# A change to a kernel

A Trainium2 kernel in Tile. Each change is traced through the code before it is run; then its result is given, and at the end why.

## The inputs

From the reference program:

~~~python
kernel_name = 'mk_macaron_d1_jaxref_r4_d3e0fe'
_drawn_inputs = setup_inputs
def setup_inputs(seed: int=0):
    np.random.seed(seed)
    _w = jnp.asarray
    def _L0_attn_setup():
        import jax, jax.numpy as jnp
        import numpy as np
        B_SZ, T, D_IN, H = (8, 256, 256, 256)
        key = jax.random.key(seed)
        ks = jax.random.split(key, 9)
        lim_u = 1.0 / np.sqrt(D_IN)
        return {'x': jax.random.normal(ks[0], (B_SZ, T, D_IN), dtype=jnp.float32), 'W_u': jax.random.uniform(ks[1], (H, D_IN), jnp.float32, -lim_u, lim_u), 'b_u': jax.random.uniform(ks[2], (H,), jnp.float32, -lim_u, lim_u), 'W_g': jax.random.uniform(ks[3], (H, D_IN), jnp.float32, -lim_u, lim_u), 'b_g': jax.random.uniform(ks[4], (H,), jnp.float32, -lim_u, lim_u), 'A': jnp.eye(H, dtype=jnp.float32) * 0.6, 'Bm': jax.random.normal(ks[5], (H, H), dtype=jnp.float32), 'Cm': jax.random.normal(ks[6], (H, H), dtype=jnp.float32), 'D': jax.random.normal(ks[7], (H,), dtype=jnp.float32)}
    _L0_attn_in = _L0_attn_setup()
    def _L0_ffn_setup():
        import math
        import jax, jax.numpy as jnp
        from jax import lax
        import numpy as np
        E = 16
        K = 2
        CF = 1.25
        key = jax.random.key(seed)
        k0, k1, k2, k3, k4 = jax.random.split(key, 5)
        B, S, D, H = (2, 512, 256, 256)
        scale = 0.02
        return {'x': jax.random.normal(k0, (B, S, D), dtype=jnp.float32), 'router_w': jax.random.normal(k1, (D, E), dtype=jnp.float32) * scale, 'gate_w': jax.random.normal(k2, (E, D, H), dtype=jnp.float32) * scale, 'up_w': jax.random.normal(k3, (E, D, H), dtype=jnp.float32) * scale, 'down_w': jax.random.normal(k4, (E, H, D), dtype=jnp.float32) * scale}
    _L0_ffn_in = _L0_ffn_setup()
    _d = {'L0_attn_x': _L0_attn_in['x'], 'L0_attn_W_u': _L0_attn_in['W_u'], 'L0_attn_b_u': _L0_attn_in['b_u'], 'L0_attn_W_g': _L0_attn_in['W_g'], 'L0_attn_b_g': _L0_attn_in['b_g'], 'L0_attn_A': _L0_attn_in['A'], 'L0_attn_Bm': _L0_attn_in['Bm'], 'L0_attn_Cm': _L0_attn_in['Cm'], 'L0_attn_D': _L0_attn_in['D'], 'L0_ffn_router_w': _L0_ffn_in['router_w'], 'L0_ffn_gate_w': _L0_ffn_in['gate_w'], 'L0_ffn_up_w': _L0_ffn_in['up_w'], 'L0_ffn_down_w': _L0_ffn_in['down_w']}
    _x0 = _d['L0_attn_x']
    _d['L0_attn_x'] = jax.random.normal(jax.random.fold_in(jax.random.key(seed), 1), (4, 2048, 256), dtype=_x0.dtype)
    del _x0
    return _d
def setup_inputs(seed=0):
    import zlib
    import numpy as np
    out = dict(_drawn_inputs(seed))
    spreads = {}
    factors = {'L0_attn_b_g': 3.414,
     'L0_attn_D': 3.651,
     'L0_ffn_router_w': 8.0,
     'L0_ffn_gate_w': 8.0,
     'L0_ffn_up_w': 8.0,
     'L0_ffn_down_w': 8.0}
    for name, (base, spread) in spreads.items():
        noise = np.random.default_rng([zlib.crc32(name.encode()), seed]).standard_normal(out[name].shape)
        drawn = base * np.exp(spread * noise) if base else spread * noise
        out[name] = jnp.asarray(drawn.astype(out[name].dtype))
    for name, factor in factors.items():
        out[name] = (out[name] * factor).astype(out[name].dtype)
    return out
~~~

## The kernel

This version passes the check below.

~~~python
from contextlib import ExitStack, nullcontext
import concourse.bass as bass
import concourse.tile as tile
from concourse import mybir
from concourse._compat import with_exitstack
from concourse.masks import make_identity, make_upper_triangular
F32 = mybir.dt.float32
I32 = mybir.dt.int32
AF = mybir.ActivationFunctionType
ALU = mybir.AluOpType
AX = mybir.AxisListType
PSUM = bass.MemoryType.PSUM
DRAM = bass.MemoryType.DRAM
P = 128
D = 256
KC = D // P
E = 16
K = 2
NTOK = 8192
GT = 8
NG = NTOK // (GT * P)
NT = NTOK // P
CAPACITY = 1280
REGION = NTOK + P
NB = (NTOK * K + E * (P - 1)) // P
PER_GROUP = GT * K
LAST = NB - (PER_GROUP * NG - (E - 1))
EPS = 1e-5
AHEAD = 5
C_TOK, C_EXP, C_W = D, D + 1, D + 3
ROW = D + 8
BATCH = 4
T = NTOK // BATCH
L = 32
NC = T // L
NS = BATCH * NC
SUB = 512
def over_last(ap, n):
    return ap.unsqueeze(len(ap.shape)).to_broadcast([*ap.shape, n])
def over_first(ap, n):
    return ap.unsqueeze(1).to_broadcast([ap.shape[0], n, *ap.shape[1:]])
def window(g):
    first = max(0, PER_GROUP * g - (E - 1))
    return first, (NB if g == NG else PER_GROUP * (g + 1) - (E - 1))
def only_after(tc, group, ins, after):
    for a in after:
        tc.add_manual_dep(
            ins,
            a.name,
            mybir.DependencyInfo(mybir.DependencyClass.Sync, mybir.DependencyReason.DATA),
            reason="rows in common",
        )
    tc.declare_no_dep(ins, group=group, keep=list(after), reason="no rows in common")
    tc.add_to_no_dep_group(group, ins)
@with_exitstack
def macaron_kernel(ctx: ExitStack, tc: tile.TileContext, t: dict, out: bass.AP):
    nc = tc.nc
    const = ctx.enter_context(tc.tile_pool(name="const", bufs=1))
    dram = ctx.enter_context(tc.tile_pool(name="dram", bufs=1, space=DRAM))
    def by_group(rows):
        return rows.rearrange("(g j p) d -> g p j d", j=GT, p=P)
    x_in = by_group(t["x"].flatten_outer_dims())
    out_v = by_group(out.flatten_outer_dims())
    ident = const.tile([P, P], F32, name="ident")
    make_identity(nc, ident)
    before = const.tile([P, P], F32, name="before")
    make_upper_triangular(nc, before, val=1.0, diag=False)
    ones = const.tile([P, P], F32, name="ones")
    nc.vector.memset(ones, 1.0)
    rev = const.tile([P, E], F32, name="rev")
    padio = const.tile([P, E], F32, name="padio")
    blk = const.tile([P, NB + 1], F32, name="blk")
    spare = const.tile([P, 1], F32, name="spare")
    dummy = const.tile([P, 1], I32, name="dummy")
    tri = const.tile([P, E, E], F32, name="tri")
    nc.gpsimd.iota(dummy, pattern=[[0, 1]], base=E * REGION, channel_multiplier=1)
    tok = const.tile([P, NT], F32, name="tok")
    with tc.tile_pool(name="count", bufs=1) as cp:
        for dst, step, base, by_p in (
            (rev, -1, E, 0),
            (padio, REGION, 0, 1),
            (blk, 1, 0, 0),
            (spare, 0, K * NTOK, 1),
            (tok, K * P, 0, K),
        ):
            i = cp.tile(list(dst.shape), I32, name="i")
            nc.gpsimd.iota(i, pattern=[[step, dst.shape[1]]], base=base, channel_multiplier=by_p)
            nc.vector.tensor_copy(dst, i)
        up = cp.tile([P, E], F32, name="up")
        nc.vector.tensor_scalar(up, rev, -1.0, float(E), ALU.mult, ALU.add)
        nc.vector.tensor_tensor(tri, over_first(up, E), over_last(up, E), ALU.is_le)
    pad = const.tile([P, ROW], F32, name="pad")
    nc.vector.memset(pad, 0.0)
    nc.vector.memset(pad[:, C_EXP : C_EXP + K], -1.0)
    nc.vector.tensor_copy(pad[:, C_TOK : C_TOK + 1], spare)
    rw = const.tile([P, KC, E], F32, name="rw")
    nc.scalar.dma_start(rw, t["router_w"].rearrange("(k p) e -> p k e", p=P))
    def load_experts(pool):
        w_gu = pool.tile([P, E, KC, 2, D], F32, name="w_gu")
        w_dn = pool.tile([P, E, KC, D], F32, name="w_dn")
        for e in range(0, E, 4):
            s = slice(e, e + 4)
            for n, w in enumerate(("gate_w", "up_w")):
                nc.sync.dma_start(
                    w_gu[:, s, :, n, :].rearrange("p e k h -> p (e k) h"),
                    t[w][s].rearrange("e (k p) h -> p (e k) h", p=P),
                )
            nc.sync.dma_start(
                w_dn[:, s].rearrange("p e k h -> p (e k) h"),
                t["down_w"][s].rearrange("e (k p) h -> p (e k) h", p=P),
            )
        return w_gu, w_dn
    in_order = {mybir.EngineType.PE, mybir.EngineType.Activation, mybir.EngineType.DVE}
    def tile_stats(pool, mv, xt, j):
        st = pool.tile([P, nc.vector.BN_STATS_DIM], F32, name="st")
        nc.vector.bn_stats(st, xt[:, j, :])
        nc.vector.bn_aggr(mv[:, j, :], st)
    def norm_stats(pool, xt):
        mv = pool.tile([P, GT, 2], F32, name="mv")
        for j in range(GT):
            tile_stats(pool, mv, xt, j)
        return mv, norm_scale(pool, mv)
    def norm_scale(pool, mv):
        ve = pool.tile([P, GT], F32, name="ve")
        nc.vector.tensor_scalar_add(ve, mv[:, :, 1], EPS)
        r = pool.tile([P, GT], F32, name="r")
        ri = r.bitcast(I32)
        nc.vector.tensor_single_scalar(ri, ve.bitcast(I32), 1, ALU.logical_shift_right)
        nc.vector.tensor_scalar(ri, ri, -1.0, float(0x5F3759DF), ALU.mult, ALU.add)
        for _ in range(3):
            q = pool.tile([P, GT], F32, name="q")
            nc.vector.scalar_tensor_tensor(q, r, -0.5, r, ALU.mult, ALU.mult)
            nc.vector.tensor_tensor(q, q, ve, ALU.mult)
            rn = pool.tile([P, GT], F32, name="rn")
            nc.vector.scalar_tensor_tensor(rn, q, 1.5, r, ALU.add, ALU.mult)
            r = rn
        return r
    def normalize(dst, src, mv, r, j):
        nc.vector.tensor_scalar(dst, src, mv[:, j, 0:1], r[:, j : j + 1], ALU.subtract, ALU.mult)
    class Half:
        def __init__(self, f):
            self.f = f
            self.x_disp = dram.tile([E * REGION + P, ROW], F32, name=f"x_disp{f}")
            self.puts = []
            self.scatters = [[] for _ in range(NG + 1)]
            self.y_disp = dram.tile([K * NTOK + LAST * P, D], F32, name=f"y_disp{f}")
            self.whole, self.front, self.back = ExitStack(), ExitStack(), ExitStack()
            self.one = self.whole.enter_context(tc.tile_pool(name=f"fone{f}", bufs=1))
            enter = self.front.enter_context
            self.sm = enter(tc.tile_pool(name=f"fsm{f}", bufs=2))
            self.xn = enter(tc.tile_pool(name=f"fxn{f}", bufs=2))
            self.xt = enter(tc.tile_pool(name=f"fxt{f}", bufs=3))
            self.ps_t = enter(tc.tile_pool(name=f"fpt{f}", bufs=1 if f == 1 else 2, space=PSUM))
            self.ps_r = enter(tc.tile_pool(name=f"fpr{f}", bufs=1, space=PSUM))
            self.ps = self.xep = self.wp = None
            self.fe = self.one.tile([P, NB + 1], F32, name="fe")
            self.fr = self.one.tile([P, NB + 1], F32, name="fr")
            nc.vector.memset(self.fe, 0.0)
            nc.vector.memset(self.fr, 0.0)
            self.full = self.one.tile([P, E], F32, name="full0")
            nc.vector.memset(self.full, 0.0)
            self.cum = None
            self.n = None
            self.b = 0
            self.loads, self.maps = [], []
            self.xes, self.xts, self.wts, self.hs, self.hts, self.es = {}, {}, {}, {}, {}, {}
            self.scatter(dummy, pad, 0)
        def scatter(self, idx, src, g):
            i = nc.gpsimd.indirect_dma_start(
                out=self.x_disp[:, :],
                out_offset=bass.IndirectOffsetOnAxis(ap=idx, axis=0),
                in_=src,
                in_offset=None,
            ).ins
            only_after(tc, f"rows{self.f}", i, [])
            self.scatters[g].append(i)
        def group(self, g, xt):
            sm = self.sm
            mv = sm.tile([P, GT, 2], F32, name="mv")
            for j in range(GT):
                tile_stats(sm, mv, xt, j)
                if j % 2:
                    yield
            r = norm_scale(sm, mv)
            xn = self.xn.tile([P, GT, ROW], F32, name="xn")
            lg = self.ps_r.tile([P, GT, E], F32, name="lg")
            nc.vector.memset(xn[:, :, C_W + K :], 0.0)
            nc.vector.tensor_copy(xn[:, :, C_TOK], tok[:, g * GT : (g + 1) * GT])
            yield
            xj = {}
            for i in range(GT + 2):
                if i < GT:
                    normalize(xn[:, i, 0:D], xt[:, i, :], mv, r, i)
                if 1 <= i <= GT:
                    j = i - 1
                    pt = self.ps_t.tile([P, KC, P], F32, name="pt")
                    for k in range(KC):
                        nc.tensor.transpose(pt[:, k, :], xn[:, j, k * P : (k + 1) * P], ident)
                    xj[j] = self.xt.tile([P, KC, P], F32, name="xt")
                    nc.scalar.copy(xj[j], pt)
                if i >= 2:
                    j = i - 2
                    for k in range(KC):
                        nc.tensor.matmul(
                            lg[:, j, :],
                            lhsT=xj[j][:, k, :],
                            rhs=rw[:, k, :],
                            start=k == 0,
                            stop=k == KC - 1,
                        )
                yield
            top = sm.tile([P, GT, K], F32, name="top")
            sel = sm.tile([P, GT, K], F32, name="sel")
            oh = sm.tile([P, GT, K, E], F32, name="oh")
            rest = lg
            for k in range(K):
                nc.vector.tensor_reduce(top[:, :, k], rest, AX.X, ALU.max)
                eq = sm.tile([P, GT, E], F32, name="eq")
                nc.vector.tensor_tensor(eq, rest, over_last(top[:, :, k], E), ALU.is_equal)
                nc.vector.tensor_tensor(eq, eq, over_first(rev, GT), ALU.mult)
                nc.vector.tensor_reduce(sel[:, :, k], eq, AX.X, ALU.max)
                nc.vector.tensor_tensor(
                    oh[:, :, k, :], over_first(rev, GT), over_last(sel[:, :, k], E), ALU.is_equal
                )
                if k < K - 1:
                    rest = sm.tile([P, GT, E], F32, name="rest")
                    nc.vector.scalar_tensor_tensor(
                        rest, oh[:, :, k, :], -1e30, lg, ALU.mult, ALU.add
                    )
                yield
            p = sm.tile([P, GT, E], F32, name="p")
            nc.vector.tensor_tensor(p, lg, over_last(top[:, :, 0], E), ALU.subtract)
            nc.scalar.activation(p, p, AF.Exp)
            rs = sm.tile([P, GT], F32, name="rs")
            nc.vector.tensor_reduce(rs, p, AX.X, ALU.add)
            nc.vector.reciprocal(rs, rs)
            pk = sm.tile([P, GT, K], F32, name="pk")
            nc.vector.tensor_tensor(pk, top, over_last(top[:, :, 0], K), ALU.subtract)
            nc.scalar.activation(pk, pk, AF.Exp)
            nc.vector.scalar_tensor_tensor(pk, pk, 0.5, over_last(rs, K), ALU.mult, ALU.mult)
            yield
            cum = sm.tile([P, GT + 1, K * E], F32, name="cum")
            if g == 0:
                nc.vector.memset(cum[:, 0, :], 0.0)
            else:
                nc.vector.tensor_copy(cum[:, 0, :], self.cum[:, GT, :])
            ohf = oh.rearrange("p j k e -> p j (k e)")
            for j in range(GT):
                nc.vector.tensor_tensor(cum[:, j + 1, :], cum[:, j, :], ohf[:, j, :], ALU.add)
            self.cum = cum
            yield
            pr = self.ps_r.tile([P, GT, K, E], F32, name="pr")
            prf = pr.rearrange("p j k e -> p (j k e)")
            nc.tensor.matmul(
                prf, lhsT=before, rhs=ohf.rearrange("p j s -> p (j s)"), start=True, stop=False
            )
            nc.tensor.matmul(
                prf,
                lhsT=ones,
                rhs=cum[:, 0:GT, :].rearrange("p j s -> p (j s)"),
                start=False,
                stop=True,
            )
            yield
            rk = sm.tile([P, GT, K, E], F32, name="rk")
            nc.scalar.copy(rk, pr)
            both = sm.tile([P, GT, E], F32, name="both")
            nc.vector.tensor_tensor(both, rk[:, :, 0, :], rk[:, :, 1, :], ALU.add)
            m = sm.tile([P, GT, K, E], F32, name="m")
            for k in range(K):
                nc.vector.tensor_tensor(m[:, :, k, :], oh[:, :, k, :], both, ALU.mult)
            yield
            pos = sm.tile([P, GT, K], F32, name="pos")
            nc.vector.tensor_reduce(pos, m, AX.X, ALU.add)
            nc.vector.tensor_tensor(rk, rk, oh, ALU.mult)
            mine = sm.tile([P, GT, K], F32, name="mine")
            nc.vector.tensor_reduce(mine, rk, AX.X, ALU.add)
            nc.vector.scalar_tensor_tensor(
                xn[:, :, C_W : C_W + K], mine, float(CAPACITY), pk, ALU.is_lt, ALU.mult
            )
            nc.vector.tensor_scalar(
                xn[:, :, C_EXP : C_EXP + K], sel, -1.0, float(E), ALU.mult, ALU.add
            )
            rowf = sm.tile([P, GT, K], F32, name="rowf")
            nc.vector.scalar_tensor_tensor(rowf, sel, -float(REGION), pos, ALU.mult, ALU.add)
            row = sm.tile([P, GT, K], I32, name="row")
            nc.vector.tensor_scalar_add(row, rowf, float(E * REGION))
            for j in range(GT):
                for k in range(K):
                    self.scatter(row[:, j, k : k + 1], xn[:, j, :], g)
                yield
            tot = self.ps_r.tile([P, K * E], F32, name="pr")
            nc.tensor.matmul(tot, lhsT=ones, rhs=cum[:, GT, :], start=True, stop=True)
            yield
            cnt = sm.tile([P, K, E], F32, name="cnt")
            nc.scalar.copy(cnt.rearrange("p k e -> p (k e)"), tot)
            n = sm.tile([P, E], F32, name="n")
            nc.vector.tensor_tensor(n, cnt[:, 0, :], cnt[:, 1, :], ALU.add)
            self.n = n
            ni = sm.tile([P, E], I32, name="ni")
            nc.vector.tensor_copy(ni, n)
            nc.vector.tensor_single_scalar(ni, ni, 7, ALU.logical_shift_right)
            full = sm.tile([P, E], F32, name="full")
            nc.vector.tensor_copy(full, ni)
            new = sm.tile([P, E], F32, name="new")
            nc.vector.tensor_tensor(new, full, self.full, ALU.subtract)
            yield
            self.list_blocks(g, self.full, new)
            self.full = full
            if g == NG - 1:
                yield
                self.end_groups()
            yield
            self.make_maps(g)
            if g == NG - 1:
                self.make_maps(NG)
            yield
        def list_blocks(self, g, old, new):
            sm = self.sm
            lo = max(0, PER_GROUP * g - (E - 1))
            hi = min(PER_GROUP * (g + 1), NB + 1) if g < NG else NB + 1
            w = hi - lo
            bs = blk[:, lo:hi]
            base = sm.tile([P, 1], F32, name="base")
            nc.vector.tensor_reduce(base, old, AX.X, ALU.add)
            tr = sm.tile([P, E, E], F32, name="tr")
            nc.vector.tensor_tensor(tr, tri, over_first(new, E), ALU.mult)
            end = sm.tile([P, E], F32, name="end")
            nc.vector.tensor_reduce(end, tr, AX.X, ALU.add)
            nc.vector.tensor_scalar(end, end, base[:, 0:1], None, ALU.add)
            q = sm.tile([P, E], F32, name="qb")
            nc.vector.tensor_tensor(q, old, new, ALU.add)
            nc.vector.tensor_tensor(q, q, end, ALU.subtract)
            dq = sm.tile([P, E], F32, name="dq")
            nc.vector.memset(dq[:, E - 1 : E], 0.0)
            nc.vector.tensor_tensor(dq[:, : E - 1], q[:, 1:], q[:, : E - 1], ALU.subtract)
            le = sm.tile([P, w, E], F32, name="le")
            nc.vector.tensor_tensor(le, over_first(end, w), over_last(bs, E), ALU.is_le)
            eb = sm.tile([P, w], F32, name="eb")
            nc.vector.tensor_reduce(eb, le, AX.X, ALU.add)
            nc.vector.tensor_tensor(le, le, over_first(dq, w), ALU.mult)
            mb = sm.tile([P, w], F32, name="mb")
            nc.vector.tensor_reduce(mb, le, AX.X, ALU.add)
            nc.vector.scalar_tensor_tensor(mb, mb, q[:, 0:1], bs, ALU.add, ALU.add)
            row = sm.tile([P, w], F32, name="rowb")
            nc.vector.tensor_scalar_mul(row, eb, float(REGION))
            nc.vector.scalar_tensor_tensor(row, mb, float(P), row, ALU.mult, ALU.add)
            ok = sm.tile([P, w], F32, name="ok")
            nc.vector.tensor_scalar(ok, bs, base[:, 0:1], None, ALU.is_ge)
            nc.vector.scalar_tensor_tensor(
                ok, eb, float(E) - 0.5, ok, ALU.is_lt, ALU.mult
            )
            for dst, src in ((self.fe, eb), (self.fr, row)):
                nc.vector.tensor_tensor(src, src, ok, ALU.mult)
                nc.vector.tensor_tensor(dst[:, lo:hi], dst[:, lo:hi], src, ALU.add)
            if g == NG:
                none = sm.tile([P, w], F32, name="none")
                nc.vector.tensor_scalar(
                    none, bs, end[:, E - 1 : E], float(E * REGION), ALU.is_ge, ALU.mult
                )
                nc.vector.tensor_tensor(
                    self.fr[:, lo:hi], self.fr[:, lo:hi], none, ALU.add
                )
        def end_groups(self):
            sm = self.sm
            padr = sm.tile([P, E], I32, name="padr")
            nc.vector.tensor_tensor(padr, self.n, padio, ALU.add)
            for e in range(E):
                self.scatter(padr[:, e : e + 1], pad, NG)
            new = sm.tile([P, E], F32, name="new")
            nc.vector.scalar_tensor_tensor(
                new, self.full, -float(P), self.n, ALU.mult, ALU.add
            )
            nc.vector.tensor_single_scalar(new, new, 0.5, ALU.is_ge)
            self.list_blocks(NG, self.full, new)
        def open_experts(self, w_gu, w_dn, alone):
            enter = self.back.enter_context
            f = self.f
            self.w_gu, self.w_dn = w_gu, w_dn
            self.xep = enter(tc.tile_pool(name=f"exe{f}", bufs=6))
            self.wp = enter(tc.tile_pool(name=f"ew{f}", bufs=3))
            self.ps = enter(tc.tile_pool(name=f"ep{f}", bufs=2, space=PSUM))
            self.ps_1 = enter(tc.tile_pool(name=f"eo{f}", bufs=2 if alone else 1, space=PSUM))
        def make_maps(self, g):
            lo, hi = window(g)
            emap = self.one.tile([1, hi - lo], I32, name=f"emap{g}")
            rmap = self.one.tile([1, hi - lo], I32, name=f"rmap{g}")
            eb = self.one.tile([P, hi - lo], F32, name=f"ebs{g}")
            nc.vector.tensor_copy(emap, self.fe[0:1, lo:hi])
            nc.vector.tensor_copy(rmap, self.fr[0:1, lo:hi])
            nc.vector.tensor_copy(eb, self.fe[:, lo:hi])
            for i in range(hi - lo):
                self.maps.append((emap[0:1, i : i + 1], rmap[0:1, i : i + 1], eb[:, i : i + 1], g))
        def load_block(self, b):
            _, rmap, _, g = self.maps[b]
            loads = self.loads
            with tc.issue_after(loads[-4]) if b >= 4 else nullcontext():
                row = nc.sync.value_load(rmap, min_val=0, max_val=E * REGION)
            xe = self.xep.tile([P, ROW], F32, name="xe")
            load = nc.sync.dma_start(xe, self.x_disp[bass.ds(row, P), :]).ins
            only_after(tc, f"rows{self.f}", load, sum(self.scatters[: g + 1], []))
            loads.append(load)
            self.xes[b] = xe
        def turn_block(self, b):
            xe = self.xes[b]
            pt = self.ps_1.tile([P, KC, P], F32, name="bt")
            for k in range(KC):
                nc.tensor.transpose(pt[:, k, :], xe[:, k * P : (k + 1) * P], ident)
            xt = self.wp.tile([P, KC, P], F32, name="xt")
            nc.scalar.copy(xt, pt)
            self.xts[b] = xt
        def weigh_block(self, b):
            xe, wp = self.xes.pop(b), self.wp
            _, _, eb, g = self.maps[b]
            wk = wp.tile([P, K], F32, name="wk")
            w = wp.tile([P, 1], F32, name="w", bufs=8)
            nc.vector.scalar_tensor_tensor(
                wk,
                xe[:, C_EXP : C_EXP + K],
                eb,
                xe[:, C_W : C_W + K],
                ALU.is_equal,
                ALU.mult,
                accum_out=w,
            )
            at = xe[:, C_TOK : C_TOK + 1]
            if g == NG:
                off = wp.tile([P, 1], F32, name="off")
                m = b - (NB - LAST)
                nc.vector.tensor_scalar(off, at, float(K * NTOK), float(m * P), ALU.is_ge, ALU.mult)
                nc.vector.tensor_tensor(off, off, at, ALU.add)
                at = off
            to = wp.tile([P, 1], I32, name="to", bufs=8)
            nc.vector.scalar_tensor_tensor(
                to, xe[:, C_EXP + 1 : C_EXP + 2], eb, at, ALU.is_equal, ALU.add
            )
            self.wts[b] = w, to
        def blocks(self, upto):
            wp, ahead = self.wp, AHEAD
            if self.b == 0:
                for b in range(ahead):
                    self.load_block(b)
                self.turn_block(0)
                self.weigh_block(0)
            last = NB + 2 if upto == NB else upto
            while self.b < last:
                i = self.b
                self.b += 1
                if i + ahead < NB:
                    self.load_block(i + ahead)
                if i < NB:
                    e = nc.tensor.value_load(self.maps[i][0], min_val=0, max_val=E - 1)
                    xt = self.xts.pop(i)
                    gu = self.ps.tile([P, 2, D], F32, name="gu")
                    for k in range(KC):
                        nc.tensor.matmul(
                            gu.rearrange("p n h -> p (n h)"),
                            lhsT=xt[:, k, :],
                            rhs=self.w_gu[:, bass.ds(e, 1), k].rearrange("p a n h -> p (a n h)"),
                            start=k == 0,
                            stop=k == KC - 1,
                        )
                    hg = wp.tile([P, D], F32, name="hg")
                    nc.scalar.activation(hg, gu[:, 0, :], AF.Silu)
                if 1 <= i <= NB:
                    pht = self.ps_1.tile([P, KC, P], F32, name="pht")
                    for k in range(KC):
                        nc.tensor.transpose(
                            pht[:, k, :], self.hs[i - 1][:, k * P : (k + 1) * P], ident
                        )
                    del self.hs[i - 1]
                    ht = wp.tile([P, KC, P], F32, name="ht")
                    nc.scalar.copy(ht, pht)
                    self.hts[i - 1] = ht
                if i < NB:
                    h = wp.tile([P, D], F32, name="h")
                    nc.vector.tensor_tensor(h, hg, gu[:, 1, :], ALU.mult)
                    self.hs[i] = h
                if i + 1 < NB:
                    self.turn_block(i + 1)
                if i >= 2:
                    b = i - 2
                    ht = self.hts.pop(b)
                    w, to = self.wts.pop(b)
                    po = self.ps_1.tile([P, D], F32, name="po")
                    for k in range(KC):
                        nc.tensor.matmul(
                            po,
                            lhsT=ht[:, k, :],
                            rhs=self.w_dn[:, bass.ds(self.es.pop(b) if k else self.es[b], 1), k]
                            .rearrange("p a d -> p (a d)"),
                            start=k == 0,
                            stop=k == KC - 1,
                        )
                    ye = wp.tile([P, D], F32, name="ye", bufs=6)
                    nc.scalar.mul(ye, po, w[:, 0:1])
                    put = nc.gpsimd.indirect_dma_start(
                        out=self.y_disp[:, :],
                        out_offset=bass.IndirectOffsetOnAxis(ap=to, axis=0),
                        in_=ye,
                        in_offset=None,
                    ).ins
                    only_after(tc, f"outputs{self.f}", put, [])
                    self.puts.append(put)
                if i < NB:
                    self.es[i] = e
                if i + 1 < NB:
                    self.weigh_block(i + 1)
                yield
        def combine(self, pool, g, xt):
            yv = self.y_disp[0 : K * NTOK, :].rearrange("(g j p k) d -> g p j k d", j=GT, p=P, k=K)
            n = GT // 2
            for i in range(0, GT, n):
                y = pool.tile([P, n, K, D], F32, name="y")
                load = nc.sync.dma_start(y, yv[g, :, i : i + n]).ins
                only_after(tc, f"outputs{self.f}", load, self.puts)
                for k in range(K):
                    xs = xt[:, i : i + n, :]
                    nc.vector.tensor_tensor(xs, xs, y[:, :, k, :], ALU.add)
    with tc.tile_pool(name="weights1", bufs=1, side="right") as wpool:
        half1 = Half(1)
        xp = half1.back.enter_context(tc.tile_pool(name="xp", bufs=3))
        xt = []
        def load_group():
            if len(xt) < NG:
                xt.append(xp.tile([P, GT, D], F32, name="x"))
                nc.sync.dma_start(xt[-1], x_in[len(xt) - 1])
        for _ in range(3):
            load_group()
        w_gu, w_dn = load_experts(wpool)
        half1.open_experts(w_gu, w_dn, False)
        def groups(first, last):
            for g in range(first, last):
                yield from half1.group(g, xt[g])
                load_group()
        with tc.manual_schedule(engines=in_order):
            for _ in groups(0, 2):
                pass
            side = groups(2, NG)
            for i, _ in enumerate(half1.blocks(NB)):
                for _ in range(3 if i % 4 else 2):
                    next(side, 0)
        half1.back.close()
        half1.front.close()
        half1.whole.close()
    xpool = ctx.enter_context(tc.tile_pool(name="x", bufs=1))
    xg = {}
    right = ExitStack()
    spool = right.enter_context(tc.tile_pool(name="states", bufs=1, side="right"))
    s_all = spool.tile([P, KC, NTOK], F32, name="s_all")
    def at_step(h, i):
        return s_all[:, h, :].rearrange("p (n i) -> p i n", i=L)[:, i, :]
    awp = right.enter_context(tc.tile_pool(name="aw", bufs=1, side="right"))
    def load_square(name, pool=awp):
        w = pool.tile([P, KC, D], F32, name=name)
        nc.scalar.dma_start(w, t[name].rearrange("(k p) d -> p k d", p=P))
        return w
    cm_t = load_square("Cm_t")
    d_b = awp.tile([P, D], F32, name="d_b")
    nc.scalar.dma_start(d_b, t["D"].partition_broadcast(P))
    with ExitStack() as scan:
        sw = scan.enter_context(tc.tile_pool(name="sw", bufs=1))
        wu_t, wg_t, bm_t = (load_square(n, sw) for n in ("Wu_t", "Wg_t", "Bm_t"))
        bias = {}
        for n in ("b_u", "b_g"):
            bias[n] = sw.tile([P, KC], F32, name=n)
            nc.scalar.dma_start(bias[n], t[n])
        pow_t = {}
        a_t = pow_t[1] = load_square("A_t", sw)
        with ExitStack() as ustack:
            enter = ustack.enter_context
            sm = enter(tc.tile_pool(name="usm", bufs=2))
            yp = enter(tc.tile_pool(name="uy", bufs=2))
            xnp = enter(tc.tile_pool(name="uxn", bufs=3))
            big = enter(tc.tile_pool(name="ubig", bufs=1))
            sgp = enter(tc.tile_pool(name="usg", bufs=2))
            pwp = enter(tc.tile_pool(name="upw", bufs=2))
            ps_t = enter(tc.tile_pool(name="upt", bufs=2, space=PSUM))
            ps_u = enter(tc.tile_pool(name="upu", bufs=4, space=PSUM))
            ps_p = enter(tc.tile_pool(name="upp", bufs=2, space=PSUM))
            def times(lhsT, rhs, h, pool, name):
                ps = pool.tile([P, rhs.shape[-1]], F32, name=name)
                for k in range(KC):
                    nc.tensor.matmul(
                        ps,
                        lhsT=lhsT[:, k, h * P : (h + 1) * P],
                        rhs=rhs[:, k, :],
                        start=k == 0,
                        stop=k == KC - 1,
                    )
                return ps
            for g in range(NG):
                xg[g] = xpool.tile([P, GT, D], F32, name=f"x{g}")
                nc.sync.dma_start(xg[g], x_in[g])
                half1.combine(yp, g, xg[g])
                mv, r = norm_stats(sm, xg[g])
                xt = big.tile([P, KC, GT * P], F32, name="xt")
                for j in range(GT):
                    xn = xnp.tile([P, D], F32, name="xn")
                    normalize(xn, xg[g][:, j, :], mv, r, j)
                    pt = ps_t.tile([P, KC, P], F32, name="pt")
                    for k in range(KC):
                        nc.tensor.transpose(pt[:, k, :], xn[:, k * P : (k + 1) * P], ident)
                    nc.scalar.copy(xt[:, :, j * P : (j + 1) * P], pt)
                subs = [slice(s, s + SUB) for s in range(0, GT * P, SUB)]
                u = big.tile([P, KC, GT * P], F32, name="u")
                for s in subs:
                    for h in range(KC):
                        ps = times(wu_t, xt[:, :, s], h, ps_u, "ps")
                        nc.scalar.activation(u[:, h, s], ps, AF.Gelu, bias=bias["b_u"][:, h : h + 1])
                for s in subs:
                    for h in range(KC):
                        ps = times(wg_t, xt[:, :, s], h, ps_u, "ps")
                        sg = sgp.tile([P, SUB], F32, name="sg")
                        nc.scalar.activation(sg, ps, AF.Sigmoid, bias=bias["b_g"][:, h : h + 1])
                        nc.vector.tensor_tensor(u[:, h, s], u[:, h, s], sg, ALU.mult)
                for s in subs:
                    t0 = g * GT * P + s.start
                    for h in range(KC):
                        ps = times(bm_t, u[:, :, s], h, ps_u, "ps")
                        nc.vector.tensor_copy(s_all[:, h, t0 : t0 + SUB], ps)
            m = load_square("A", pwp)
            mt = a_t
            power = 1
            while power < T // 2:
                power *= 2
                sq = pwp.tile([P, KC, D], F32, name="sq") if power < T // 2 else None
                sq_t = (sw if power >= L else pwp).tile(
                    [P, KC, D], F32, name=f"pow{power}" if power >= L else "sq_t"
                )
                for h in range(KC):
                    nc.scalar.copy(sq_t[:, h, :], times(m, mt, h, ps_p, "pp"))
                    if sq is not None:
                        nc.scalar.copy(sq[:, h, :], times(mt, m, h, ps_p, "pp"))
                m, mt = sq, sq_t
                pow_t[power] = sq_t
        fp = scan.enter_context(tc.tile_pool(name="sf", bufs=2))
        gp = scan.enter_context(tc.tile_pool(name="sg", bufs=1))
        pss = scan.enter_context(tc.tile_pool(name="sps", bufs=2, space=PSUM))
        def step(lhsT, rhs, n):
            ps = [pss.tile([P, NS], F32, name=f"ps{h}") for h in range(KC)]
            for k in range(KC):
                for h in range(KC):
                    nc.tensor.matmul(
                        ps[h][:, :n],
                        lhsT=lhsT[:, k, h * P : (h + 1) * P],
                        rhs=rhs[k],
                        start=k == 0,
                        stop=k == KC - 1,
                    )
            return ps
        carry = [gp.tile([P, BATCH, NC + 1], F32, name=f"carry{h}") for h in range(KC)]
        for h in range(KC):
            nc.vector.memset(carry[h][:, :, 0:1], 0.0)
        f = [at_step(h, 0) for h in range(KC)]
        for i in range(1, L):
            ps = step(a_t, f, NS)
            nf = []
            for h in range(KC):
                if i < L - 1:
                    dst = fp.tile([P, NS], F32, name=f"f{h}")
                    nc.vector.tensor_tensor(dst, ps[h], at_step(h, i), ALU.add)
                    nf.append(dst)
                else:
                    nc.vector.tensor_tensor(
                        carry[h][:, :, 1:],
                        ps[h].rearrange("p (b c) -> p b c", b=BATCH),
                        at_step(h, i).rearrange("p (b c) -> p b c", b=BATCH),
                        ALU.add,
                    )
            f = nf
        s = 1
        while s < NC:
            n = NC - s
            ps = step(pow_t[L * s], [c[:, :, 1 : 1 + n] for c in carry], BATCH * n)
            for h in range(KC):
                dst = carry[h][:, :, 1 + s :]
                nc.vector.tensor_tensor(
                    dst, ps[h][:, : BATCH * n].rearrange("p (b c) -> p b c", b=BATCH), dst, ALU.add
                )
            s *= 2
        f = [c[:, :, 0:NC] for c in carry]
        for i in range(L):
            ps = step(a_t, f, NS)
            f = []
            for h in range(KC):
                dst = fp.tile([P, NS], F32, name=f"f{h}")
                nc.vector.tensor_tensor(dst, ps[h], at_step(h, i), ALU.add)
                nc.scalar.copy(at_step(h, i), dst)
                f.append(dst)
    half2 = Half(2)
    with tc.tile_pool(name="yt", bufs=3) as ytp, tc.tile_pool(
        name="yps", bufs=3, space=PSUM
    ) as yps:
        for g in range(NG):
            for j in range(GT):
                t0 = (g * GT + j) * P
                py = yps.tile([P, D], F32, name="py")
                for k in range(KC):
                    nc.tensor.matmul(
                        py,
                        lhsT=s_all[:, k, t0 : t0 + P],
                        rhs=cm_t[:, k, :],
                        start=k == 0,
                        stop=k == KC - 1,
                    )
                yt = ytp.tile([P, D], F32, name="yt")
                nc.vector.tensor_tensor(yt, py, d_b, ALU.add)
                nc.vector.tensor_tensor(xg[g][:, j, :], xg[g][:, j, :], yt, ALU.add)
            for _ in half2.group(g, xg[g]):
                pass
    half2.front.close()
    right.close()
    with tc.tile_pool(name="weights2", bufs=1, side="right") as wpool:
        w_gu, w_dn = load_experts(wpool)
        half2.open_experts(w_gu, w_dn, True)
        with tc.manual_schedule(engines=in_order):
            for _ in half2.blocks(NB):
                pass
        half2.back.close()
        half2.whole.close()
    with tc.tile_pool(name="yo", bufs=4) as yop:
        for g in range(NG):
            half2.combine(yop, g, xg[g])
            nc.scalar.dma_start(out_v[g], xg[g])
def kernel(
    L0_attn_x,
    L0_attn_W_u,
    L0_attn_b_u,
    L0_attn_W_g,
    L0_attn_b_g,
    L0_attn_A,
    L0_attn_Bm,
    L0_attn_Cm,
    L0_attn_D,
    L0_ffn_router_w,
    L0_ffn_gate_w,
    L0_ffn_up_w,
    L0_ffn_down_w,
):
    import numpy as np
    import concourse.bacc as bacc
    from concourse.bass_utils import run_bass_kernel_spmd
    def turned(w):
        return np.ascontiguousarray(np.asarray(w).T)
    def by_partition(b):
        return turned(np.asarray(b).reshape(KC, P))
    arrays = {
        "x": np.asarray(L0_attn_x),
        "Wu_t": turned(L0_attn_W_u),
        "Wg_t": turned(L0_attn_W_g),
        "b_u": by_partition(L0_attn_b_u),
        "b_g": by_partition(L0_attn_b_g),
        "A": np.asarray(L0_attn_A),
        "A_t": turned(L0_attn_A),
        "Bm_t": turned(L0_attn_Bm),
        "Cm_t": turned(L0_attn_Cm),
        "D": np.asarray(L0_attn_D),
        "router_w": np.asarray(L0_ffn_router_w),
        "gate_w": np.asarray(L0_ffn_gate_w),
        "up_w": np.asarray(L0_ffn_up_w),
        "down_w": np.asarray(L0_ffn_down_w),
    }
    arrays = {f"in_{n}_dram": np.ascontiguousarray(a) for n, a in arrays.items()}
    nc = bacc.Bacc("TRN2", target_bir_lowering=False, num_devices=1)
    aps = {
        n[3:-5]: nc.dram_tensor(n, a.shape, mybir.dt.from_np(a.dtype), kind="ExternalInput").ap()
        for n, a in arrays.items()
    }
    out = nc.dram_tensor("out_dram", (BATCH, T, D), F32, kind="ExternalOutput").ap()
    with tile.TileContext(nc) as tc:
        macaron_kernel(tc, aps, out)
    r = run_bass_kernel_spmd(nc, [arrays], core_ids=[0])
    return r.results[0]["out_dram"]
~~~

## The check

Each version is built for the chip and then run in the instruction-level simulator with its race detector on. The run must end, and the outputs must be finite and agree with the reference within bounds. A version can fail by a data race, a semaphore race, a deadlock, NaN or inf, wrong values, a read of memory that it has not written, or a refusal by the build. The simulator fills memory that was never written with NaN and refuses most reads of bytes that still belong to an earlier tile. Tile gives a tile its slot at its first write; tiles of one tag take their slots in the order in which the code first writes them, while other ready work may be reordered; a deadlock over slots is found when the kernel is built.

## Change 1, to the kernel above

~~~diff
--- before.py
+++ after.py
@@ -26,6 +26,8 @@
 PER_GROUP = GT * K
 LAST = NB - (PER_GROUP * NG - (E - 1))
 EPS = 1e-5
+SLOT = 0.95
+LAG = 3
 AHEAD = 5
 C_TOK, C_EXP, C_W = D, D + 1, D + 3
 ROW = D + 8
@@ -120,21 +122,29 @@
         for j in range(GT):
             tile_stats(pool, mv, xt, j)
         return mv, norm_scale(pool, mv)
-    def norm_scale(pool, mv):
+    def norm_scale_steps(pool, mv):
         ve = pool.tile([P, GT], F32, name="ve")
         nc.vector.tensor_scalar_add(ve, mv[:, :, 1], EPS)
         r = pool.tile([P, GT], F32, name="r")
         ri = r.bitcast(I32)
         nc.vector.tensor_single_scalar(ri, ve.bitcast(I32), 1, ALU.logical_shift_right)
         nc.vector.tensor_scalar(ri, ri, -1.0, float(0x5F3759DF), ALU.mult, ALU.add)
-        for _ in range(3):
+        for n in range(3):
             q = pool.tile([P, GT], F32, name="q")
             nc.vector.scalar_tensor_tensor(q, r, -0.5, r, ALU.mult, ALU.mult)
             nc.vector.tensor_tensor(q, q, ve, ALU.mult)
-            rn = pool.tile([P, GT], F32, name="rn")
+            rn = pool.tile([P, GT], F32, name="rn" if n < 2 else "scale")
             nc.vector.scalar_tensor_tensor(rn, q, 1.5, r, ALU.add, ALU.mult)
             r = rn
+            yield 0.6
         return r
+    def norm_scale(pool, mv):
+        steps = norm_scale_steps(pool, mv)
+        while True:
+            try:
+                next(steps)
+            except StopIteration as end:
+                return end.value
     def normalize(dst, src, mv, r, j):
         nc.vector.tensor_scalar(dst, src, mv[:, j, 0:1], r[:, j : j + 1], ALU.subtract, ALU.mult)
     class Half:
@@ -179,27 +189,26 @@
             mv = sm.tile([P, GT, 2], F32, name="mv")
             for j in range(GT):
                 tile_stats(sm, mv, xt, j)
-                if j % 2:
-                    yield
-            r = norm_scale(sm, mv)
+                yield 0.6
+            r = yield from norm_scale_steps(sm, mv)
             xn = self.xn.tile([P, GT, ROW], F32, name="xn")
             lg = self.ps_r.tile([P, GT, E], F32, name="lg")
             nc.vector.memset(xn[:, :, C_W + K :], 0.0)
             nc.vector.tensor_copy(xn[:, :, C_TOK], tok[:, g * GT : (g + 1) * GT])
-            yield
+            yield 0.3
             xj = {}
-            for i in range(GT + 2):
+            for i in range(GT + LAG + 1):
                 if i < GT:
                     normalize(xn[:, i, 0:D], xt[:, i, :], mv, r, i)
-                if 1 <= i <= GT:
-                    j = i - 1
+                if 0 <= i - LAG < GT:
+                    j = i - LAG
                     pt = self.ps_t.tile([P, KC, P], F32, name="pt")
                     for k in range(KC):
                         nc.tensor.transpose(pt[:, k, :], xn[:, j, k * P : (k + 1) * P], ident)
                     xj[j] = self.xt.tile([P, KC, P], F32, name="xt")
                     nc.scalar.copy(xj[j], pt)
-                if i >= 2:
-                    j = i - 2
+                if i > LAG:
+                    j = i - LAG - 1
                     for k in range(KC):
                         nc.tensor.matmul(
                             lg[:, j, :],
@@ -208,7 +217,7 @@
                             start=k == 0,
                             stop=k == KC - 1,
                         )
-                yield
+                yield 0.5
             top = sm.tile([P, GT, K], F32, name="top")
             sel = sm.tile([P, GT, K], F32, name="sel")
             oh = sm.tile([P, GT, K, E], F32, name="oh")
@@ -217,8 +226,10 @@
                 nc.vector.tensor_reduce(top[:, :, k], rest, AX.X, ALU.max)
                 eq = sm.tile([P, GT, E], F32, name="eq")
                 nc.vector.tensor_tensor(eq, rest, over_last(top[:, :, k], E), ALU.is_equal)
+                yield 0.6
                 nc.vector.tensor_tensor(eq, eq, over_first(rev, GT), ALU.mult)
                 nc.vector.tensor_reduce(sel[:, :, k], eq, AX.X, ALU.max)
+                yield 0.6
                 nc.vector.tensor_tensor(
                     oh[:, :, k, :], over_first(rev, GT), over_last(sel[:, :, k], E), ALU.is_equal
                 )
@@ -227,18 +238,20 @@
                     nc.vector.scalar_tensor_tensor(
                         rest, oh[:, :, k, :], -1e30, lg, ALU.mult, ALU.add
                     )
-                yield
+                yield 0.6
             p = sm.tile([P, GT, E], F32, name="p")
             nc.vector.tensor_tensor(p, lg, over_last(top[:, :, 0], E), ALU.subtract)
             nc.scalar.activation(p, p, AF.Exp)
+            yield 0.3
             rs = sm.tile([P, GT], F32, name="rs")
             nc.vector.tensor_reduce(rs, p, AX.X, ALU.add)
             nc.vector.reciprocal(rs, rs)
             pk = sm.tile([P, GT, K], F32, name="pk")
             nc.vector.tensor_tensor(pk, top, over_last(top[:, :, 0], K), ALU.subtract)
             nc.scalar.activation(pk, pk, AF.Exp)
+            yield 0.6
             nc.vector.scalar_tensor_tensor(pk, pk, 0.5, over_last(rs, K), ALU.mult, ALU.mult)
-            yield
+            yield 0.2
             cum = sm.tile([P, GT + 1, K * E], F32, name="cum")
             if g == 0:
                 nc.vector.memset(cum[:, 0, :], 0.0)
@@ -247,8 +260,9 @@
             ohf = oh.rearrange("p j k e -> p j (k e)")
             for j in range(GT):
                 nc.vector.tensor_tensor(cum[:, j + 1, :], cum[:, j, :], ohf[:, j, :], ALU.add)
+                if j % 4 == 3:
+                    yield 0.8
             self.cum = cum
-            yield
             pr = self.ps_r.tile([P, GT, K, E], F32, name="pr")
             prf = pr.rearrange("p j k e -> p (j k e)")
             nc.tensor.matmul(
@@ -261,18 +275,20 @@
                 start=False,
                 stop=True,
             )
-            yield
+            yield 0.3
             rk = sm.tile([P, GT, K, E], F32, name="rk")
             nc.scalar.copy(rk, pr)
+            yield 0.3
             both = sm.tile([P, GT, E], F32, name="both")
             nc.vector.tensor_tensor(both, rk[:, :, 0, :], rk[:, :, 1, :], ALU.add)
             m = sm.tile([P, GT, K, E], F32, name="m")
             for k in range(K):
                 nc.vector.tensor_tensor(m[:, :, k, :], oh[:, :, k, :], both, ALU.mult)
-            yield
+            yield 0.9
             pos = sm.tile([P, GT, K], F32, name="pos")
             nc.vector.tensor_reduce(pos, m, AX.X, ALU.add)
             nc.vector.tensor_tensor(rk, rk, oh, ALU.mult)
+            yield 0.9
             mine = sm.tile([P, GT, K], F32, name="mine")
             nc.vector.tensor_reduce(mine, rk, AX.X, ALU.add)
             nc.vector.scalar_tensor_tensor(
@@ -281,6 +297,7 @@
             nc.vector.tensor_scalar(
                 xn[:, :, C_EXP : C_EXP + K], sel, -1.0, float(E), ALU.mult, ALU.add
             )
+            yield 0.8
             rowf = sm.tile([P, GT, K], F32, name="rowf")
             nc.vector.scalar_tensor_tensor(rowf, sel, -float(REGION), pos, ALU.mult, ALU.add)
             row = sm.tile([P, GT, K], I32, name="row")
@@ -288,10 +305,10 @@
             for j in range(GT):
                 for k in range(K):
                     self.scatter(row[:, j, k : k + 1], xn[:, j, :], g)
-                yield
+                yield 0.4
             tot = self.ps_r.tile([P, K * E], F32, name="pr")
             nc.tensor.matmul(tot, lhsT=ones, rhs=cum[:, GT, :], start=True, stop=True)
-            yield
+            yield 0.3
             cnt = sm.tile([P, K, E], F32, name="cnt")
             nc.scalar.copy(cnt.rearrange("p k e -> p (k e)"), tot)
             n = sm.tile([P, E], F32, name="n")
@@ -304,17 +321,16 @@
             nc.vector.tensor_copy(full, ni)
             new = sm.tile([P, E], F32, name="new")
             nc.vector.tensor_tensor(new, full, self.full, ALU.subtract)
-            yield
-            self.list_blocks(g, self.full, new)
-            self.full = full
+            old, self.full = self.full, full
+            yield 0.9
+            yield from self.list_blocks(g, old, new)
             if g == NG - 1:
-                yield
-                self.end_groups()
-            yield
+                yield from self.end_groups()
             self.make_maps(g)
+            yield 0.5
             if g == NG - 1:
                 self.make_maps(NG)
-            yield
+                yield 0.5
         def list_blocks(self, g, old, new):
             sm = self.sm
             lo = max(0, PER_GROUP * g - (E - 1))
@@ -325,34 +341,44 @@
             nc.vector.tensor_reduce(base, old, AX.X, ALU.add)
             tr = sm.tile([P, E, E], F32, name="tr")
             nc.vector.tensor_tensor(tr, tri, over_first(new, E), ALU.mult)
+            yield 0.6
             end = sm.tile([P, E], F32, name="end")
             nc.vector.tensor_reduce(end, tr, AX.X, ALU.add)
             nc.vector.tensor_scalar(end, end, base[:, 0:1], None, ALU.add)
+            yield 0.7
             q = sm.tile([P, E], F32, name="qb")
             nc.vector.tensor_tensor(q, old, new, ALU.add)
             nc.vector.tensor_tensor(q, q, end, ALU.subtract)
             dq = sm.tile([P, E], F32, name="dq")
             nc.vector.memset(dq[:, E - 1 : E], 0.0)
             nc.vector.tensor_tensor(dq[:, : E - 1], q[:, 1:], q[:, : E - 1], ALU.subtract)
+            yield 0.6
             le = sm.tile([P, w, E], F32, name="le")
             nc.vector.tensor_tensor(le, over_first(end, w), over_last(bs, E), ALU.is_le)
+            yield 0.7
             eb = sm.tile([P, w], F32, name="eb")
             nc.vector.tensor_reduce(eb, le, AX.X, ALU.add)
+            yield 0.7
             nc.vector.tensor_tensor(le, le, over_first(dq, w), ALU.mult)
+            yield 0.7
             mb = sm.tile([P, w], F32, name="mb")
             nc.vector.tensor_reduce(mb, le, AX.X, ALU.add)
+            yield 0.7
             nc.vector.scalar_tensor_tensor(mb, mb, q[:, 0:1], bs, ALU.add, ALU.add)
             row = sm.tile([P, w], F32, name="rowb")
             nc.vector.tensor_scalar_mul(row, eb, float(REGION))
             nc.vector.scalar_tensor_tensor(row, mb, float(P), row, ALU.mult, ALU.add)
+            yield 0.7
             ok = sm.tile([P, w], F32, name="ok")
             nc.vector.tensor_scalar(ok, bs, base[:, 0:1], None, ALU.is_ge)
             nc.vector.scalar_tensor_tensor(
                 ok, eb, float(E) - 0.5, ok, ALU.is_lt, ALU.mult
             )
+            yield 0.4
             for dst, src in ((self.fe, eb), (self.fr, row)):
                 nc.vector.tensor_tensor(src, src, ok, ALU.mult)
                 nc.vector.tensor_tensor(dst[:, lo:hi], dst[:, lo:hi], src, ALU.add)
+                yield 0.4
             if g == NG:
                 none = sm.tile([P, w], F32, name="none")
                 nc.vector.tensor_scalar(
@@ -367,12 +393,13 @@
             nc.vector.tensor_tensor(padr, self.n, padio, ALU.add)
             for e in range(E):
                 self.scatter(padr[:, e : e + 1], pad, NG)
+                yield 0.2
             new = sm.tile([P, E], F32, name="new")
             nc.vector.scalar_tensor_tensor(
                 new, self.full, -float(P), self.n, ALU.mult, ALU.add
             )
             nc.vector.tensor_single_scalar(new, new, 0.5, ALU.is_ge)
-            self.list_blocks(NG, self.full, new)
+            yield from self.list_blocks(NG, self.full, new)
         def open_experts(self, w_gu, w_dn, alone):
             enter = self.back.enter_context
             f = self.f
@@ -462,6 +489,7 @@
                         )
                     hg = wp.tile([P, D], F32, name="hg")
                     nc.scalar.activation(hg, gu[:, 0, :], AF.Silu)
+                yield
                 if 1 <= i <= NB:
                     pht = self.ps_1.tile([P, KC, P], F32, name="pht")
                     for k in range(KC):
@@ -478,6 +506,7 @@
                     self.hs[i] = h
                 if i + 1 < NB:
                     self.turn_block(i + 1)
+                yield
                 if i >= 2:
                     b = i - 2
                     ht = self.hts.pop(b)
@@ -534,12 +563,17 @@
                 yield from half1.group(g, xt[g])
                 load_group()
         with tc.manual_schedule(engines=in_order):
-            for _ in groups(0, 2):
+            one, two = groups(0, 1), groups(1, 2)
+            for i, _ in enumerate(one):
+                if i >= GT:
+                    next(two)
+            for _ in two:
                 pass
-            side = groups(2, NG)
-            for i, _ in enumerate(half1.blocks(NB)):
-                for _ in range(3 if i % 4 else 2):
-                    next(side, 0)
+            side, time = groups(2, NG), 0.0
+            for _ in half1.blocks(NB):
+                time += SLOT
+                while time > 0:
+                    time -= next(side, SLOT)
         half1.back.close()
         half1.front.close()
         half1.whole.close()
~~~

### Trace

1. Hunks in order.
   - `SLOT`, `LAG` are new constants.
   - `norm_scale` becomes a generator, `norm_scale_steps`, plus a driver; the last tile has the new tag `scale`.
   - `group` yields costs at more points, and its transposes trail the normalisation by `LAG`. Touched: `xn`, PSUM `pt`, `lg`, `pr`, SBUF `xt`.
   - `self.full` is swapped before a yield.
   - `list_blocks` and `end_groups` become generators.
   - `blocks` yields three times per trip.
   - The caller interleaves groups 0 and 1, then paces `side` by `time`.

2. Generators. A bare call to a generator would do nothing. `list_blocks` is called in two places, both `yield from`; `end_groups` likewise. `r = yield from norm_scale_steps(sm, mv)` takes the returned tile. `norm_stats` calls the driver, which returns `end.value`. No body is dropped.

3. Tag `scale`. It is written by the third `scalar_tensor_tensor` before any `normalize`. Tag `rn` now has two tiles, each read in the next trip. Growth is 32 bytes per slot, two slots per pool, so the space sum is unaffected in practice.

4. The loop with `LAG = 3`. Trips are i = 0..11. At i=0, tile 0 is normalised only. At i=3, tile 3 is normalised, tile 0 is transposed and `xj[0]` is written. At i=4, `xj[1]` is written and `lg[:,0,:]` computed. At i=7 the last tile is normalised. At i=10, `xj[7]` is written; at i=11, `lg[:,7,:]` is computed. Every transpose follows its normalisation, and at most two `xj` live in three slots. Each `start` in the `lg` bank follows the completed pair of the previous j, and the Trainium skill's PSUM page says `first_mm` clears bits and not data, so finished sums stay.

5. Interleaving positions. Segments of a group: stats 1-8, norm 9-11, `xn` setup 12, loop 13-24, top 25-30, `p` 31, `rs`/`pk` 32, 33, `cum` 34-35, `pr` 36, `rk` 37, then 38-40, scatters 41-48, `tot` 49, `cnt` 50, lists 51-61, maps 62. `next(two)` starts at i=8, so segment m of group 1 follows segment m+8 of group 0. `st` of group 1 starts after all eight of group 0.

6. Could `lg`, in `ps_r` with `bufs=1`, close a cycle? Group 1's first `lg` matmul is in segment 17, after group 0's 25. Group 0's last reader is the `p` subtraction in its segment 31, later in code. The matmul therefore waits for an instruction written after it.
   - PE stops there.
   - DVE has group 0's 26-31 and group 1's `normalize` for i=4..7. The former read `lg` of group 0 (complete since segment 24), `rev`, `eq`, `rest`, `top`, `sel`, `oh`; the latter read x, `mv`, `scale`. None needs PE or ACT work queued behind the stall.
   - `p` is written by DVE, and only its `Exp` is on ACT. ACT may stand behind group 1's `pt` copies, but the subtraction does not need ACT.
   - DVE reaches `p`, `lg` is freed, PE continues, then ACT.

   The graph is acyclic with each of the three engines in its own order. The argument `engines=in_order` names those engines; whether the build imposes one order across them is not printed, so a small doubt remains.

7. Other single-slot tiles. `pt` is copied in the segment that writes it. For tag `pr`: `pr0` 36, copied 37; `pr1` after 44, copied after 45; `tot0` 49, copied 50; `tot1` after 57. Each reader precedes the next writer in code. This closes without a forward wait.

8. Is `self.cum` correct for group 1? Group 1 reads it in its 34, after group 0's 42; group 0 sets it on resuming after 35. It finds group 0's tile. `tot` uses the local `cum`. Group 1 sets `self.cum` later, and group 2 reads that. Two `cum` slots hold both groups.

9. `self.full`: group 0 swaps in its 50, group 1 in its 50 after 58, so `old` is group 0's `full`. Both then run `list_blocks`; group 1's first list segment falls after group 0's 59. Each list tag (`base`, `tr`, `end`, `qb`, `dq`, `le`, `eb`, `mb`, `rowb`, `ok`) is taken once per group, so two slots suffice. The `fe` windows are 0:16 and 1:32. Group 0's map reads only entry 0, which group 1 does not write. The map of group 1, entries 1..16, is made after both additions.

10. After group 0's 62 segments, group 1 has run 54; `for _ in two` finishes it. `x3` loads after group 0 ends, `x4` after group 1. Three x slots suffice, and `xt[1]` was preloaded.

11. Pacing: does `self.maps` hold entry b when `load_block(b)` runs? Groups 0 and 1 give entries 0..16. Entry 17 is wanted at trip i=12, which starts after 36 ticks, time 34.2. Cost of group 2 before `make_maps`: 4.8 + 1.8 + 0.3 + 6.0 = 12.9; selection 3.6 gives 16.5; 1.1 gives 17.6; `cum` 1.6 gives 19.2; `pr`, `rk` 0.6 gives 19.8; 0.9 + 0.9 + 0.8 gives 22.4; scatters 3.2 gives 25.6; 0.3 + 0.9 gives 26.8; lists 0.6+0.7+0.6+0.7+0.7+0.7+0.7+0.7+0.4+0.8 = 6.6 gives 33.4. A segment runs while earlier cost is below the time, and 34.2 exceeds 33.4, so the map exists, by one tick.

12. Later: entry 33 is wanted at i=28, time 79.8, and is made at 33.9 + 33.4 = 67.3. Each group before the last costs 33.9, and the last 44.2, against 16 × 2.85 = 45.6, so slack grows. Total side cost is about 214; blocks give 145 × 3 × 0.95 = 413, so `side` ends inside, end lists included, and `next(side, SLOT)` ends the `while`.

13. Do DRAM reads still follow scatters? `load_block` keeps `self.scatters[: g + 1]`; all of group g's scatters, pads included for NG, are appended before `make_maps(g)` lets its loads exist. `puts` are complete before `combine`.

14. In `blocks` the new yields move no line within a trip. `gu` pairs stay adjacent, and side matmuls enter other tiles. `gu`, `hg`, `xts` and `es` cross a yield as locals or under their keys. Half 2 only exhausts the generators.

15. Weighing: the riskiest access is group 1's first `lg` matmul, closed by the `p` subtraction that DVE reaches unaided; the map lookup at trip 12 closes by 34.2 over 33.4. No fault follows from the printed lines, so a pass is expected, with a build deadlock over `lg` as the residual risk.

Verdict before the run: it passes the check (chance of passing: 85 in 100).

### Result

The version passed the check. It also gave the right result on a Trainium2 chip.

## Why change 1 passed

A near version deadlocked:

~~~text
DeadlockException: Deadlock detected!
Tile rn_289 (needed by I-290, InstTensorScalarPtr from kernel.py::137) is waiting for a slot of tag 'rn' (without tag= or offset=, a tile's tag is its name) of pool 'fsm1' (bufs=2); all of that tag's slots are held by rn_227, rn_276.
Tile x_693 (needed by I-694, InstDMACopy from kernel.py::556) is waiting for a slot of tag 'x' (without tag= or offset=, a tile's tag is its name) of pool 'xp' (bufs=3); all of that tag's slots are held by x_143, x_145, x_147.
If the tiles on a line above must be live at the same time, raise bufs= for their tag or give some of them another tag.
  line 805, in kernel: with tile.TileContext(nc) as tc:
~~~

From that version to this one:

~~~diff
--- before.py
+++ after.py
@@ -130,9 +130,9 @@
         nc.vector.tensor_single_scalar(ri, ve.bitcast(I32), 1, ALU.logical_shift_right)
         nc.vector.tensor_scalar(ri, ri, -1.0, float(0x5F3759DF), ALU.mult, ALU.add)
-        for _ in range(3):
+        for n in range(3):
             q = pool.tile([P, GT], F32, name="q")
             nc.vector.scalar_tensor_tensor(q, r, -0.5, r, ALU.mult, ALU.mult)
             nc.vector.tensor_tensor(q, q, ve, ALU.mult)
-            rn = pool.tile([P, GT], F32, name="rn")
+            rn = pool.tile([P, GT], F32, name="rn" if n < 2 else "scale")
             nc.vector.scalar_tensor_tensor(rn, q, 1.5, r, ALU.add, ALU.mult)
             r = rn
@@ -322,7 +322,7 @@
             new = sm.tile([P, E], F32, name="new")
             nc.vector.tensor_tensor(new, full, self.full, ALU.subtract)
+            old, self.full = self.full, full
             yield 0.9
-            yield from self.list_blocks(g, self.full, new)
-            self.full = full
+            yield from self.list_blocks(g, old, new)
             if g == NG - 1:
                 yield from self.end_groups()
~~~

The place most likely to break is the scale that each group keeps for `normalize`, in pool `fsm1` with two slots per tag. Group 1 trails group 0 by eight segments, so its three Newton steps follow group 0's loop trips 4, 5 and 6. Group 0 still reads its final `r` at trip 7.

In the near version all three results had the tag `rn`. Group 0's third result held one slot and group 1's first took the other. Group 1's second write then stood ahead of group 0's remaining `normalize` reads on DVE, which `manual_schedule(engines=in_order)` keeps in order. The message fits: `rn_289` waits while `rn_227` and `rn_276` hold both slots. By the code, `rn_227` is likely group 0's final result and `rn_276` group 1's first. The `x_693` line likely follows from this.

The line `name="rn" if n < 2 else "scale"` separates the long-lived result. Each `rn` is now last read in the next Newton step, and the two groups' `scale` tiles fill two slots. The deciding rule, from the message and the order of the code, is that a tile cannot take a slot whose last reader comes later on the same in-order engine.

The trace in hindsight. The forecast was right. The recount agrees: the map of group 2 is made with 33.4 of cost before it against 34.2 of time, 54 segments of group 1 run beside group 0, and `side` costs 213.7 against 413.25.

Step 6 decided the verdict by closing the wait over `lg`; its doubt about order across engines is settled by the build. The real risk was missed. Step 3 noted the `scale` tag but tested only space, that it is written before any `normalize`, and that each `rn` is read in the next trip, and step 7 took up only single-slot tiles. Neither asked whether group 0's final scale outlives group 1's Newton steps.

To carry over. When two generators that share a pool are interleaved under a fixed engine order, list for each tag every tile written between a long-lived tile's first write and its last read, and compare the live count with `bufs`, for multi-slot tags as well as single-slot ones.
